# Constant setup folded into the projection block, with start-up loads, weight scaling and value-weight preparation reordered

A Trainium2 kernel in raw Bass, reviewed for correctness before it was run.

## The reference

~~~python
import numpy as np
import jax
import jax.numpy as jnp
def _softmax(x, axis=-1):
    return jax.nn.softmax(x, axis=axis)
def _gelu(x):
    return jax.nn.gelu(x, approximate=True)
def _silu(x):
    return jax.nn.silu(x)
def _sigmoid(x):
    return jax.nn.sigmoid(x)
def _layernorm(x, axis=-1, eps=1e-05):
    m = jnp.mean(x, axis=axis, keepdims=True)
    v = jnp.var(x, axis=axis, keepdims=True)
    return (x - m) / jnp.sqrt(v + eps)
def _scatter_add(tgt, idx, src, axis=0):
    return tgt.at[idx].add(src)
def _segment_sum(src, seg, n):
    return jax.ops.segment_sum(src, seg, n)
kernel_name = 'mk_seq_preln_d1_jaxref_r4_7a21b0'
def setup_inputs(seed: int=0):
    np.random.seed(seed)
    _w = jnp.asarray
    def _L0_attn_setup():
        import jax, jax.numpy as jnp
        import numpy as np
        N_EMBD = 256
        N_HEAD = 16
        HEAD = N_EMBD // N_HEAD
        key = jax.random.key(seed)
        ks = jax.random.split(key, 6)
        B, S = (4, 512)
        scale = 1.0 / np.sqrt(N_EMBD)
        return {'x': jax.random.normal(ks[0], (B, S, N_EMBD), dtype=jnp.float32), 'Wq': jax.random.normal(ks[1], (N_EMBD, N_EMBD), dtype=jnp.float32) * scale, 'Wk': jax.random.normal(ks[2], (N_EMBD, N_EMBD), dtype=jnp.float32) * scale, 'Wv': jax.random.normal(ks[3], (N_EMBD, N_EMBD), dtype=jnp.float32) * scale, 'Wo': jax.random.normal(ks[4], (N_EMBD, N_EMBD), dtype=jnp.float32) * scale, 'bo': jnp.zeros((N_EMBD,), dtype=jnp.float32)}
    _L0_attn_in = _L0_attn_setup()
    def _L0_ffn_setup():
        import jax, jax.numpy as jnp
        import numpy as np
        INT8_MAX = 127.0
        def _absmax_scale(x, axes):
            amax = jnp.max(jnp.abs(x), axis=axes, keepdims=True)
            return jnp.maximum(amax, 1e-12) / INT8_MAX
        key = jax.random.key(seed)
        k1, k2 = jax.random.split(key)
        lhs = jax.random.normal(k1, (4, 2048, 256), dtype=jnp.float32)
        rhs = jax.random.normal(k2, (256, 256), dtype=jnp.float32)
        return {'lhs': lhs, 'rhs': rhs}
    _L0_ffn_in = _L0_ffn_setup()
    _d = {'L0_attn_x': _L0_attn_in['x'], 'L0_attn_Wq': _L0_attn_in['Wq'], 'L0_attn_Wk': _L0_attn_in['Wk'], 'L0_attn_Wv': _L0_attn_in['Wv'], 'L0_attn_Wo': _L0_attn_in['Wo'], 'L0_attn_bo': _L0_attn_in['bo'], 'L0_ffn_rhs': _L0_ffn_in['rhs']}
    _x0 = _d['L0_attn_x']
    _d['L0_attn_x'] = jax.random.normal(jax.random.fold_in(jax.random.key(seed), 1), (4, 2048, 256), dtype=_x0.dtype)
    del _x0
    return _d
def reference(L0_attn_x, L0_attn_Wq, L0_attn_Wk, L0_attn_Wv, L0_attn_Wo, L0_attn_bo, L0_ffn_rhs):
    def _L0_attn_ref(x, Wq, Wk, Wv, Wo, bo):
        import jax, jax.numpy as jnp
        import numpy as np
        N_EMBD = 256
        N_HEAD = 16
        HEAD = N_EMBD // N_HEAD
        B, S, _ = x.shape
        def split_heads(t):
            return t.reshape(B, S, N_HEAD, HEAD).transpose(0, 2, 1, 3)
        q = split_heads(x @ Wq)
        k = split_heads(x @ Wk)
        v = split_heads(x @ Wv)
        scores = jnp.einsum('bhqd,bhkd->bhqk', q, k) * HEAD ** (-0.5)
        causal = jnp.tril(jnp.ones((S, S), dtype=bool))
        scores = jnp.where(causal, scores, -jnp.inf)
        weights = jax.nn.softmax(scores, axis=-1)
        out = jnp.einsum('bhqk,bhkd->bhqd', weights, v)
        out = out.transpose(0, 2, 1, 3).reshape(B, S, N_EMBD)
        return out @ Wo + bo
    def _L0_ffn_ref(lhs, rhs):
        import jax, jax.numpy as jnp
        import numpy as np
        INT8_MAX = 127.0
        def _absmax_scale(x, axes):
            amax = jnp.max(jnp.abs(x), axis=axes, keepdims=True)
            return jnp.maximum(amax, 1e-12) / INT8_MAX
        lhs_scale = _absmax_scale(lhs, (2,))
        rhs_scale = _absmax_scale(rhs, (0,))
        q_lhs = jnp.clip(jnp.round(lhs / lhs_scale), -INT8_MAX, INT8_MAX).astype(jnp.int8)
        q_rhs = jnp.clip(jnp.round(rhs / rhs_scale), -INT8_MAX, INT8_MAX).astype(jnp.int8)
        acc = jax.lax.dot_general(q_lhs, q_rhs, (((2,), (0,)), ((), ())), preferred_element_type=jnp.int32)
        return acc.astype(jnp.float32) * lhs_scale * rhs_scale
    x = L0_attn_x
    x = x + _L0_attn_ref(_layernorm(x, axis=-1), L0_attn_Wq, L0_attn_Wk, L0_attn_Wv, L0_attn_Wo, L0_attn_bo)
    x = x + _L0_ffn_ref(_layernorm(x, axis=-1), L0_ffn_rhs)
    return x
_drawn_inputs = setup_inputs
def setup_inputs(seed=0):
    import zlib
    import numpy as np
    out = dict(_drawn_inputs(seed))
    spreads = {'L0_attn_bo': (0.0, 0.1)}
    factors = {}
    for name, (base, spread) in spreads.items():
        noise = np.random.default_rng([zlib.crc32(name.encode()), seed]).standard_normal(out[name].shape)
        drawn = base * np.exp(spread * noise) if base else spread * noise
        out[name] = jnp.asarray(drawn.astype(out[name].dtype))
    for name, factor in factors.items():
        out[name] = (out[name] * factor).astype(out[name].dtype)
    return out
~~~

## The kernel before

This version passed the check below.

Parts that the change does not touch are left out, as marked.

~~~python
import concourse.bass as bass
from concourse import mybir
from contextlib import ExitStack
F32 = mybir.dt.float32
F16 = mybir.dt.float16
BF16 = mybir.dt.bfloat16
I32 = mybir.dt.int32
ALU = mybir.AluOpType
ACT = mybir.ActivationFunctionType
AX = mybir.AxisListType
B, S, D = 4, 2048, 256
H, DH = 16, 16
P = 128
CH = 512
NCH = S // CH
NC = B * NCH
TPC = CH // P
KC = D // P
G = 4
NG = H // G
ITS = B * NG
NT = S // P
VW = 288
VS = DH + 1
HROWS = 3 * DH
MPARTS = 2
SROWS = HROWS + MPARTS
HALF = 64
PARTS = 3
NEG = -3.0e38
EPS = 1e-5
MAGIC = 12582912.0
SCALE = float(DH) ** -0.5
WBOUND = 16.0
ONE = 32768.0
EXPONENT = 0x7F800000
TERMS = ((0, 0), (1, 0), (0, 1))
# ... lines 38 to 44 left out
STEPS = steps_of_iteration()
NSTEP = len(STEPS)
WIDE = [sum(n for _, _, n in parts) for _, parts in STEPS]
ON_DIAGONAL = [0, 1, 3, 2]
LAG = 3
PRING = 4
# ... lines 51 to 64 left out
KINDS = kinds_of_iteration()
DIAG = [([(0, 3, 0)], [384]), ([(1, 3, 0)], [384]), ([(0, 1, 0), (1, 1, 256)], [128, 384]),
# ... lines 67 to 76 left out
TURNS, TAIL = order_of_turns()
BEGUN = TAIL[0] + 1 + 12
RING = 3
ENDS = [k for k in range(NSTEP) if k + 1 == NSTEP or STEPS[k + 1][0] != STEPS[k][0]]
VALUES = [value_blocks(k) for k in range(NSTEP)]
BEFORE = (
# ... lines 83 to 92 left out
AHEAD = 9
# ... lines 94 to 99 left out
BLOCKS = [(k, block) for k in range(NSTEP) for block in range(len(VALUES[k]))]
BEHIND_SCORES = sum(len(VALUES[k]) for k in range(NSTEP - LAG, NSTEP))
# ... lines 102 to 109 left out
def build(nc, x, Wq, Wk, Wv, Wo, bo, Wf, out):
    x_t = x.rearrange("b s d -> (b s) d")
    out_t = out.rearrange("b s d -> (b s) d")
    def dram(name, shape, dt):
        return nc.dram_tensor(name, shape, dt, kind="Internal").ap()
# ... lines 115 to 118 left out
    with ExitStack() as ctx:
        PS = ctx.enter_context(nc.psum_tensor("psum", [P, 8, 512], F32))
        identf = ctx.enter_context(nc.sbuf_tensor("identf", [P, P], F32))
        identb = ctx.enter_context(nc.sbuf_tensor("identb", [P, P], BF16))
        identh = ctx.enter_context(nc.sbuf_tensor("identh", [P, P], F16))
        maskid = ctx.enter_context(nc.sbuf_tensor("maskid", [P, 2, P], BF16))
        mask = ctx.enter_context(nc.sbuf_tensor("mask", [P, 2, P], BF16))
        eps = ctx.enter_context(nc.sbuf_tensor("eps", [P, 1], F32))
        scale = ctx.enter_context(nc.sbuf_tensor("score_scale", [P, 1], F32))
        F = last_phase_buffers(nc, ctx)
        F.vback = ctx.enter_context(nc.sbuf_tensor("f_vback", [P, KC], F32))
        constants(nc, identf, identb, identh, maskid, mask, eps)
        with ExitStack() as inner:
            A = attention_buffers(nc, inner)
            M = max_pass_buffers(nc, inner)
            project(nc, x_t, Wq, Wk, Wv, qk_d, PS, identf, identh, maskid, mask, eps, scale, A, M, F)
            attend(nc, x_t, qk_d, u_d, r_d, o_d, out_t, PS, identf, identb, identh, maskid, mask, eps, scale, Wo, bo, Wf, A, M, F)
class Attention:
    pass
def attention_buffers(nc, ctx):
    A = Attention()
    A.Q = [ctx.enter_context(nc.sbuf_tensor(f"Q{p}", [P, 2, S], F16)) for p in range(2)]
    A.K = [ctx.enter_context(nc.sbuf_tensor(f"K{p}", [P, 2, S], F16)) for p in range(2)]
    A.V = ctx.enter_context(nc.sbuf_tensor("V", [P, B * NT, VW], F32))
    A.chunk_in = [[ctx.enter_context(nc.semaphore(f"chunk_in{p}{c}")) for c in range(NCH)] for p in range(2)]
    A.stored = [ctx.enter_context(nc.semaphore(f"stored{s}")) for s in range(2)]
    A.STORES = 16 * 2 * 2 * KC
    A.LOADS = 8
    return A
def load_attention(sp, A, qk_d, it, c):
    p = it % 2
    cols = slice(c * CH, (c + 1) * CH)
# ... lines 151 to 169 left out
def max_pass_buffers(nc, ctx):
    M = MaxPass()
    M.pmax = ctx.enter_context(nc.sbuf_tensor("pmax", [P, 2, 2, NT, 4], F32))
    M.pblk = ctx.enter_context(nc.sbuf_tensor("pblk", [P, 2, 2, NCH, 4], F32))
    M.negm = ctx.enter_context(nc.sbuf_tensor("negm", [P, G * NT], F32))
    M.mparts = ctx.enter_context(nc.sbuf_tensor("mparts", [P, MPARTS, G * NT], F16))
    M.mT = ctx.enter_context(nc.sbuf_tensor("mT", [P, P], F16))
    M.mx_ready = ctx.enter_context(nc.semaphore("mx_ready"))
    M.mx_free = ctx.enter_context(nc.semaphore("mx_free"))
    M.comb = ctx.enter_context(nc.semaphore("comb"))
    M.mp_ready = ctx.enter_context(nc.semaphore("mp_ready"))
    M.mT_ready = ctx.enter_context(nc.semaphore("mT_ready"))
    M.mrows_in = ctx.enter_context(nc.semaphore("mrows_in"))
# ... lines 183 to 186 left out
    return M
def max_turn_on_pe(nc, pe, n, PS, A, M, identh, maskid, mask):
    Q, K, mx_ready, mx_free, MB = A.Q, A.K, M.mx_ready, M.mx_free, M.MB
    def max_bank(it, kind, half, bank):
# ... lines 191 to 221 left out
    if kind is None:
        pe.wait_ge(M.mp_ready, it + 1)
        nc.tensor.transpose(PS[:, at, :].bitcast(F16)[:, 0:P],
                            M.mparts[:].rearrange("p x q -> p (x q)"), identh[:]).then_inc(mx_ready, 1)
        return
    for c in chunks_of(kind) - M.arrived[it]:
# ... lines 228 to 232 left out
def combine_maxima(nc, dve, it, M):
# ... lines 234 to 240 left out
    nc.vector.tensor_reduce(negm[:], pmax[:].rearrange("p f h q j -> p (f h q) j"), axis=AX.X, op=ALU.max,
                            negate=True).then_inc(comb, 1)
    dve.wait_ge(comb, it * COMB + 2)
    nc.vector.tensor_scalar(mparts[:, 0, :], negm[:], 1.0 / ONE, None, ALU.mult).then_inc(comb, 1)
# ... lines 245 to 247 left out
def take_maxima(nc, dve, it, PS, M):
# ... lines 249 to 251 left out
    dve.wait_ge(M.mx_ready, n + 1)
    nc.vector.tensor_copy(M.mT[:], PS[:, M.MB + 2 * (n % 2), :].bitcast(F16)[:, 0:P]).then_inc(M.mx_free, 1)
    dve.wait_ge(M.mx_free, n + 1)
    dve.sem_inc(M.mT_ready, 1)
# ... lines 256 to 279 left out
def last_phase_buffers(nc, ctx):
    def sb(name, shape, dt=F32):
        return ctx.enter_context(nc.sbuf_tensor("f_" + name, shape, dt))
    F = LastPhase()
# ... lines 284 to 291 left out
    F.x_in = [ctx.enter_context(nc.semaphore(f"f_x_in{s}")) for s in range(4)]
    F.group_u, F.group_r = (F.rs[s][:].rearrange("p k n -> p (k n)") for s in range(2))
    F.group_in, F.group_ready, F.group_out = (ctx.enter_context(nc.semaphore(n)) for n in
# ... lines 295 to 299 left out
ORDER = list(range(NC - NCH)) + list(reversed(range(NC - NCH, NC)))
WHOLE = ITS - NG
READY = NC - NCH
UNITS, DELAY, UNDER = 6, 3, 14
PERIODS = NC + DELAY + 2
ADDED = 0
INSIDE, BEHIND = (0, 1, 2, 3, 4, 5), (1, 5, 0, 2, 3, 4)
# ... lines 307 to 309 left out
def load_heads(sp, F, u_d, r_d, j, o, first, heads):
    s, b, c = j % 4, ORDER[j] // NCH, ORDER[j] % NCH
    rows = slice(first * DH, (first + heads) * DH)
    src = slice(b * H + o * (P // DH) + first, b * H + o * (P // DH) + first + heads)
    sp.dma_start(F.us[s][rows, o, :], u_d[src, 0:DH, c * CH:(c + 1) * CH]).then_inc(F.x_in[s], 16)
    inverses = r_d[src, c * CH:(c + 1) * CH].unsqueeze(1).to_broadcast([heads, DH, CH])
    sp.dma_start(F.rs[s][rows, o, :], inverses).then_inc(F.x_in[s], 16)
def load_last_phase(sp, F, x_t, u_d, r_d, o_d, j):
    s, b, c = j % 4, ORDER[j] // NCH, ORDER[j] % NCH
    for o in range(KC):
# ... lines 320 to 331 left out
def load_group(sp, F, u_d, r_d, gi):
    for half in range(2):
        rows, cols = slice(half * HALF, (half + 1) * HALF), slice(half * S // 2, (half + 1) * S // 2)
        heads = slice(gi * G, (gi + 1) * G)
        sp.dma_start(F.group_u[rows, :], u_d[heads, 0:DH, cols]).then_inc(F.group_in, 16)
        inverses = r_d[heads, cols].unsqueeze(1).to_broadcast([G, DH, S // 2])
        sp.dma_start(F.group_r[rows, :], inverses).then_inc(F.group_in, 16)
def store_group(sp, F, o_d, gi):
    sp.wait_ge(F.group_ready, gi + 1)
    for half in range(2):
        rows, cols = slice(half * HALF, (half + 1) * HALF), slice(half * S // 2, (half + 1) * S // 2)
        sp.dma_start(o_d[gi * G:(gi + 1) * G, :, cols], F.group_u[rows, :]).then_inc(F.group_out, 16)
def constants(nc, identf, identb, identh, maskid, mask, eps):
    with ExitStack() as ctx:
        set_ = ctx.enter_context(nc.semaphore("c_set"))
        done = ctx.enter_context(nc.semaphore("c_done"))
        block = ctx.enter_context(nc.Block())
        @block.gpsimd
        def _(pool):
            for m in (identf, identb, identh, maskid, mask):
                nc.gpsimd.memset(m[:], 0.0).then_inc(set_, 1)
            nc.gpsimd.memset(eps[:], EPS).then_inc(done, 1)
            pool.wait_ge(set_, 5)
            for m in (identf, identb, identh):
                nc.gpsimd.affine_select(out=m[:], in_=m[:], compare_op=ALU.not_equal, fill=1.0, base=0,
                                        pattern=[[-1, P]], channel_multiplier=1).then_inc(done, 1)
            for half in range(2):
                rows = slice(half * HALF, (half + 1) * HALF)
                pool.wait_ge(done, 4 + 4 * half)
                for i in range(2):
                    nc.gpsimd.affine_select(out=maskid[rows, i, :], in_=maskid[rows, i, :],
                                            compare_op=ALU.not_equal, fill=1.0, base=i * HALF,
                                            pattern=[[-1, P]], channel_multiplier=1).then_inc(done, 1)
                    nc.gpsimd.affine_select(out=mask[rows, i, :], in_=mask[rows, i, :], compare_op=ALU.is_ge,
                                            fill=NEG, base=i * HALF, pattern=[[-1, P]],
                                            channel_multiplier=1).then_inc(done, 1)
            pool.wait_ge(done, 12)
def project(nc, x_t, Wq, Wk, Wv, qk_d, PS, identf, identh, maskid, mask, eps, scale, A, M, F):
    ctx = ExitStack()
    with ctx:
        def sb(name, shape, dt=F32):
            return ctx.enter_context(nc.sbuf_tensor(name, shape, dt))
        def sem(name):
            return ctx.enter_context(nc.semaphore(name))
        xs, xn = F.xs[0:2], F.xs[2:4]
        xp = [F.us[s][:].rearrange("p k n -> p (k n)").bitcast(F16).rearrange("p (i t d) -> p i t d", i=2, t=TPC)
              for s in range(2)]
        xT = [F.rs[s][:].rearrange("p k n -> p (k n)").bitcast(F16).rearrange("p (i k n) -> p i k n", i=2, k=KC)
# ... lines 380 to 391 left out
        gmax = sb("gmax", [2, 1])
        gpow = sb("gpow", [2, 1])
        gdiag = sb("gdiag", [2, 2])
        ones2 = sb("ones2", [2, P])
        wpow = sb("wpow", [P, 2])
        winv = sb("winv_qk", [P, 2])
        w_in = sem("w_in")
        x_in = [sem(f"x_in{s}") for s in range(2)]
        fixed = sem("fixed")
        pmax_set = sem("pmax_set")
        wmax_ready = sem("wmax_ready")
        wmaxT = sem("wmaxT")
        pow_ready = sem("pow_ready")
# ... lines 405 to 427 left out
        QK = 2 * KC
        PLACES, FIRST, COMBINE = 6, 2, NC - 2
# ... lines 430 to 441 left out
        def _(sp):
            def load(n):
                sp.dma_start(xs[n % 2][:], x_t[n * CH:(n + 1) * CH, :]
                             .rearrange("(t p) d -> p t d", p=P)).then_inc(x_in[n % 2], 16)
            load(0)
            for t, src in zip(w, (Wq, Wk, Wv)):
                sp.dma_start(t[:], src.rearrange("(k p) n -> p k n", p=P)).then_inc(w_in, 16)
            load(1)
            for n in range(NC):
                b, c, s = n // NCH, n % NCH, n % 2
                if n + 2 < NC:
                    sp.wait_ge(xn_ready, 2 * n + 2)
                    load(n + 2)
                for i in range(2):
                    sp.wait_ge(lo_ready, n * QK + KC * (i + 1))
                    for p in range(2):
                        for o in range(KC):
                            heads = slice(b * H + o * (P // DH), b * H + (o + 1) * (P // DH))
                            sp.dma_start(qk_d[i][heads, p, :, c * CH:(c + 1) * CH],
                                         part[s][p][:, i * KC + o, :]).then_inc(stored[s], 16)
                    if n == COMBINE and i == 0:
                        max_rows(sp, A.Q, M, 0)
                if n < NCH:
                    if n == 0:
                        sp.wait_ge(fixed, 2)
                    sp.wait_ge(stored[s], (n // 2 + 1) * STORES)
                    load_attention(sp, A, qk_d, 0, n)
                elif n < 2 * NCH:
                    if n == NCH:
# ... lines 471 to 473 left out
        def _(pool):
            def constant_rows(k):
                for half in range(2):
                    rows = slice(half * HALF + 32, (half + 1) * HALF)
                    nc.gpsimd.memset(k[rows, :, :], ONE).then_inc(fixed, 1)
            def normalise(n):
                s = n % 2
                pool.wait_ge(rstd_ready, n + 1)
                pool.wait_ge(xn_ready, 2 * n)
                pool.wait_ge(xl_ready, 2 * n - 2)
                for t in range(TPC):
                    i = nc.gpsimd.tensor_scalar(xn[s][:, t, :], xs[s][:, t, :], nmean[s][:, t:t + 1],
                                                rstd[s][:, t:t + 1], ALU.add, ALU.mult)
                    if t % 2 == 1:
                        i.then_inc(xn_ready, 1)
            def low_rows(n):
                s = n % 2
                for half in range(2):
                    at = slice(2 * half, 2 * half + 2)
                    pool.wait_ge(xh_ready, 2 * n + half + 1)
                    if n >= 2 and half == 0:
                        pool.wait_ge(tposed, n - 1)
                    nc.gpsimd.tensor_tensor(xp[s][:, 1, at, :], xn[s][:, at, :], xp[s][:, 0, at, :],
                                            ALU.subtract).then_inc(xl_ready, 1)
            low_rows(0)
            low_rows(1)
            pool.wait_ge(xl_ready, 4)
            constant_rows(A.K[0])
            pool.wait_ge(fixed, 2)
            nc.gpsimd.memset(A.V[:, :, H * VS:VW], 0.0).then_inc(fixed, 1)
            nc.gpsimd.memset(A.V[:, :, 0:H * VS].rearrange("p k (h e) -> p k h e", e=VS)[:, :, :, DH], 1.0
                             ).then_inc(fixed, 1)
            pool.wait_ge(fixed, 4)
            normalise(2)
            low_rows(2)
            pool.wait_ge(xl_ready, 6)
            constant_rows(A.K[1])
            pool.wait_ge(fixed, 6)
            for n in range(3, NC):
                normalise(n)
                low_rows(n)
        @block.vector
        def _(dve):
            def statistics(n):
                s = n % 2
                dve.wait_ge(x_in[s], (n // 2 + 1) * 16)
                if n >= 2:
                    dve.wait_ge(xn_ready, 2 * n - 2)
                for t in range(TPC):
                    i = nc.vector.bn_stats(stats[s][:, t, :], xs[s][:, t, :])
# ... lines 524 to 534 left out
            def normalise(n):
                s = n % 2
                dve.wait_ge(rstd_ready, n + 1)
                for t in range(TPC):
                    i = nc.vector.tensor_scalar(xn[s][:, t, :], xs[s][:, t, :], nmean[s][:, t:t + 1],
                                                rstd[s][:, t:t + 1], ALU.add, ALU.mult)
                    if t % 2 == 1:
                        i.then_inc(xn_ready, 1)
            def low_part(n, j):
                s = n % 2
# ... lines 545 to 552 left out
                if n == COMBINE and place == 0:
                    combine_maxima(nc, dve, 0, M)
                if n == COMBINE and place == 2:
                    take_maxima(nc, dve, 0, PS, M)
            def scale_weights():
                nc.vector.memset(ones2[:], 1.0).then_inc(w_step, 1)
                dve.wait_ge(w_in, 48)
                for i in range(2):
                    m = nc.vector.tensor_reduce(wmax[:, i:i + 1], w[i][:].rearrange("p k n -> p (k n)"), axis=AX.X,
                                                op=ALU.max, apply_absolute_value=True)
                m.then_inc(wmax_ready, 1)
                dve.wait_ge(wmaxT, 1)
                nc.vector.tensor_reduce(gmax[:], PS[0:2, 7, 0:P], axis=AX.X, op=ALU.max).then_inc(w_step, 1)
                dve.wait_ge(w_step, 2)
                nc.vector.tensor_scalar(gmax[:], gmax[:], 1e-12, None, ALU.max).then_inc(w_step, 1)
                dve.wait_ge(w_step, 3)
                nc.vector.tensor_scalar(gpow[:].bitcast(I32), gmax[:].bitcast(I32), EXPONENT, None,
                                        ALU.bitwise_and).then_inc(w_step, 1)
                dve.wait_ge(w_step, 4)
                nc.vector.tensor_scalar(gdiag[:], identf[0:2, 0:2], gpow[:, 0:1], None,
                                        ALU.mult).then_inc(pow_ready, 1)
                dve.wait_ge(pow_spread, 1)
                nc.vector.tensor_scalar(wpow[:], PS[:, 7, 256:258], 1.0 / WBOUND, None, ALU.mult).then_inc(w_step, 1)
                dve.wait_ge(w_step, 5)
                nc.vector.reciprocal(winv[:], wpow[:]).then_inc(w_step, 1)
                nc.vector.scalar_tensor_tensor(out=scale[:], in0=wpow[:, 0:1], scalar=SCALE,
                                               in1=wpow[:, 1:2], op0=ALU.mult, op1=ALU.mult).then_inc(w_step, 1)
                dve.wait_ge(w_step, 6)
# ... lines 581 to 587 left out
                dve.wait_ge(w_step, 7)
            def scale_value_weight():
                dve.wait_ge(vT_raw, 1)
                of = PS[:, 6, :].rearrange("p (o r) -> p o r", o=KC)
                nc.vector.tensor_reduce(cmax[:], of, axis=AX.X, op=ALU.max,
                                        apply_absolute_value=True).then_inc(v_step, 1)
                dve.wait_ge(v_step, 1)
                nc.vector.tensor_scalar(cmax[:], cmax[:], 1e-12, None, ALU.max).then_inc(v_step, 1)
# ... lines 596 to 612 left out
            variance(0)
            nc.vector.memset(M.pmax[:], NEG).then_inc(pmax_set, 1)
            one_over_std(0)
            normalise(0)
            scale_weights()
            statistics(1)
            variance(1)
            dve.wait_ge(pmax_set, 1)
            one_over_std(1)
            normalise(1)
            scale_value_weight()
            for n in range(NC):
                low_part(n, 0)
                turns(n, 0)
                low_part(n, 1)
                turns(n, 1)
                low_part(n, 2)
                turns(n, 2)
                low_part(n, 3)
                turns(n, 3)
                if n + 2 < NC:
                    statistics(n + 2)
                    variance(n + 2)
                turns(n, 4)
                if n + 2 < NC:
                    one_over_std(n + 2)
                turns(n, 5)
        @block.scalar
        def _(act):
            def root(n):
                s = n % 2
                act.wait_ge(var_ready, n + 1)
                nc.scalar.activation(std[s][:], mv[s][:, :, 1], ACT.Sqrt, bias=eps[:, 0:1]).then_inc(std_ready, 1)
            def high_rows(n, half):
                s, at = n % 2, slice(2 * half, 2 * half + 2)
                act.wait_ge(xn_ready, 2 * n + half + 1)
                if n >= 2 and half == 0:
                    act.wait_ge(tposed, n - 1)
                nc.scalar.copy(xp[s][:, 0, at, :], xn[s][:, at, :]).then_inc(xh_ready, 1)
            def take_xT(n):
                act.wait_ge(tposed, n + 1)
                if n >= 2:
                    act.wait_ge(v_ready, (n - 1) * KC)
                for i in range(2):
                    nc.scalar.copy(xT[n % 2][:, i].rearrange("p k t -> p (k t)"),
                                   PS[:, i, :].bitcast(F16)).then_inc(xT_ready, 1)
            root(0)
            for half in range(2):
                high_rows(0, half)
            root(1)
            take_xT(0)
            for half in range(2):
                high_rows(1, half)
            act.wait_ge(vT_back, 1)
            nc.scalar.copy(wp[2][:].rearrange("p i k c -> p (i k c)"),
                           PS[:, 7, :].bitcast(F16)).then_inc(wv_ready, 1)
            for n in range(NC):
                s = n % 2
                for j in range(QK):
                    act.wait_ge(qk_ready, n * QK + j + 1)
                    if n >= 2 and j == 0:
                        act.wait_ge(stored[s], n // 2 * STORES)
                    nc.scalar.copy(part[s][0][:, j], PS[:, j, :]).then_inc(hi_ready, 1)
                    if j < 2 <= n + 1 < NC:
                        high_rows(n + 1, j)
                if n + 1 < NC:
                    take_xT(n + 1)
                else:
                    nc.scalar.preload_act_table_set("natural_log_exp_and_others")
                for j in range(KC):
                    if j == 1 and n + 2 < NC:
                        root(n + 2)
                    act.wait_ge(v_ready, n * KC + j + 1)
                    nc.scalar.copy(A.V[:, n * TPC + 2 * j:n * TPC + 2 * j + 2, 0:H * VS]
                                   .rearrange("p t (h e) -> p t h e", e=VS)[:, :, :, 0:DH],
                                   PS[:, 2 + j, :].rearrange("p (t h d) -> p t h d", h=H, d=DH)
                                   ).then_inc(v_taken, 1)
        @block.tensor
        def _(pe):
# ... lines 692 to 696 left out
            def transpose(n):
                s = n % 2
                pe.wait_ge(xl_ready, 2 * n + 2)
                if n >= 1:
                    pe.wait_ge(lo_ready, (n - 1) * QK + 2)
# ... lines 702 to 707 left out
                m.then_inc(tposed, 1)
            def value_weight(back):
                if not back:
                    for o in range(KC):
# ... lines 712 to 717 left out
                for i in range(2):
                    for k in range(KC):
                        for o in range(KC):
                            at = ((i * KC + k) * KC + o) * P
                            m = nc.tensor.transpose(PS[:, 7, :].bitcast(F16)[:, at:at + P],
                                                    vT[:, i, o, k * P:(k + 1) * P], identh[:])
                m.then_inc(vT_back, 1)
            pe.wait_ge(wmax_ready, 1)
            nc.tensor.transpose(PS[0:2, 7, 0:P], wmax[:], identf[:]).then_inc(wmaxT, 1)
            value_weight(False)
            transpose(0)
            pe.wait_ge(pow_ready, 1)
            nc.tensor.matmul(PS[:, 7, 256:258], ones2[:], gdiag[:], start=True, stop=True).then_inc(pow_spread, 1)
            for n in range(NC):
                s = n % 2
                pe.wait_ge(xT_ready, 2 * n + 1)
                for j in range(QK):
                    i, o = j // KC, j % KC
                    if n == 0 and o == 0:
                        pe.wait_ge(w_scaled, 2 * i + 2)
                    if n >= 1 and i == 1:
                        pe.wait_ge(v_taken, (n - 1) * KC + o + 1)
                    for of_w, of_x in TERMS:
                        if j == 0 and of_x == 1:
                            pe.wait_ge(xT_ready, 2 * n + 2)
                        for k in range(KC):
                            m = nc.tensor.matmul(PS[:, j, :], wp[i][:, of_w, k, o * P:(o + 1) * P],
                                                 xT[s][:, of_x, k, :], start=(of_w, of_x, k) == (0, 0, 0),
                                                 stop=(of_x, k) == (1, KC - 1))
                    m.then_inc(qk_ready, 1)
                    if n == 0 and j == 1:
                        value_weight(True)
                    turns(n, j)
                if n + 1 < NC:
                    transpose(n + 1)
                turns(n, 4)
                if n == 0:
                    pe.wait_ge(wv_ready, 1)
                for j in range(KC):
                    pe.wait_ge(lo_ready, n * QK + KC + j + 1)
                    for t in (2 * j, 2 * j + 1):
                        for of_w, of_x in TERMS:
# ... lines 760 to 767 left out
def attend(nc, x_t, qk_d, u_d, r_d, o_d, out_t, PS, identf, identb, identh, maskid, mask, eps, scale, Wo, bo, Wf, A, M, F):
    ctx = ExitStack()
    SN, sums, inv = F.SN, F.sums, F.inv
    with ctx:
        def sb(name, shape, dt=F32):
            return ctx.enter_context(nc.sbuf_tensor(name, shape, dt))
        def sem(name):
            return ctx.enter_context(nc.semaphore(name))
# ... lines 776 to 833 left out
        PIECES = [((NCH - 1 - i) * CH, CH) for i in range(NCH)]
        YB, TB, ZB = M.MB, M.MB + 2, M.MB + 2
# ... lines 836 to 853 left out
        SB, UB, MB = 0, RING, M.MB
        NS = G * NSTEP
        block = ctx.enter_context(nc.Block())
        @block.sync
        def _(sp):
# ... lines 859 to 863 left out
            def inverses_from(it):
                sp.wait_ge(inv_ready, it + 1)
                sp.dma_start(r_d[it * G:(it + 1) * G, :].rearrange("h (a n) -> (h a) n", n=SN),
                             inv[:]).then_inc(r_stored, 16)
            sp.dma_start(wf[:], Wf.rearrange("(k p) n -> p k n", p=P)).then_inc(w_in, 16)
            sp.dma_start(bo_in[:], bo.rearrange("(o n) -> o n", o=1)).then_inc(w_in, 16)
            sp.dma_start(F.wo[:], Wo.rearrange("(k p) n -> p k n", p=P)).then_inc(w_in, 16)
            for s in range(2):
                sp.wait_ge(A.stored[s], NC // 2 * A.STORES)
# ... lines 873 to 908 left out
            def last_inverses(i):
                cols, n, at = piece_of(i)
                sp.wait_ge(linv_ready, i + 1)
                sp.dma_start(r_d[(ITS - 1) * G:, cols].rearrange("h (a n) -> h a n", n=n),
                             linv[:, at]).then_inc(lr_stored, 16)
            def load(j):
                sp.wait_ge(x1_ready, j - 3)
                sp.wait_ge(F.group_out, min(WHOLE, (ORDER[j] // NCH + 1) * NG) * 32)
# ... lines 917 to 949 left out
        def _(pe):
            def scores(it, k, pair):
                c, parts = STEPS[k]
                for half in range(2):
# ... lines 954 to 962 left out
                    m.then_inc(s_ready, 1)
            def values(it, k, block):
                c, parts = STEPS[k]
                kb, at, to, n = VALUES[k][block]
# ... lines 967 to 980 left out
            def ffn_weight(stage):
                if stage == 0:
                    pe.wait_ge(w_in, 48)
                    for o in range(KC):
                        for k in range(KC):
# ... lines 986 to 1075 left out
        @block.scalar
        def _(act):
            by = nc.scalar.alloc_register("score_scale")
            nc.scalar.reg_load(by, scale[0:1, 0:1].bitcast(I32))
            def take(it, ci):
                n = it * NCH + ci
                act.wait_ge(p_free, it * NSTEP + ENDS[ci] + 1)
                if n >= 2:
                    act.wait_ge(u_stored[ci % 2], n // 2 * 16)
                nc.scalar.copy(ust[ci % 2][:], PS[:, UB, :]).then_inc(u_staged, 1)
            def over_scale(j, half):
                if half == 0:
                    act.wait_ge(over_ready, j + 1)
                for t in (2 * half, 2 * half + 1):
                    i = nc.scalar.activation(hn[j % 3][:, t, :], hn[j % 3][:, t, :], ACT.Copy,
# ... lines 1091 to 1093 left out
            def take_hT(j):
                act.wait_ge(hT_ps, j + 1)
                if j >= 2:
                    act.wait_ge(z_ready, j - 1)
                nc.scalar.copy(hT[j % 2][:].rearrange("p k t -> p (k t)"),
                               PS[:, TB, :].bitcast(BF16)).then_inc(hT_ready, 1)
            def log_of_variance(j):
                act.wait_ge(var_ready, j + 1)
                nc.scalar.activation(logvar[j % 2], mv[j % 2][:, :, 1], ACT.Ln, bias=eps[:, 0:1]).then_inc(log_ready, 1)
            def one_over_std(j):
                act.wait_ge(log_ready, j + 1)
                nc.scalar.activation(rstd[j % 4][:], logvar[j % 2], ACT.Exp, scale=-0.5).then_inc(rstd_ready, 1)
            def unit(p, u):
                if u in (0, 1) and 0 <= p - 2 < NC:
# ... lines 1108 to 1114 left out
            for it in range(ITS):
                for k, n in enumerate(WIDE):
                    g = it * NSTEP + k
                    if g == 0:
                        act.wait_ge(A.stored[0], NC // 2 * A.STORES)
                    if g == PRING - 2:
                        act.wait_ge(A.stored[1], NC // 2 * A.STORES)
                    for h in range(G):
                        if h == 2 and k - LAG in ENDS:
# ... lines 1124 to 1126 left out
                        i = it * NS + G * k + h
                        act.wait_ge(s_ready, i + 1)
                        if h == 0 and g >= PRING:
                            act.wait_ge(p_free, g - PRING + 1)
                        nc.scalar.activation(prob[g % PRING][:, h, 0:n], PS[:, SB + i % RING, 0:n],
                                             ACT.Exp, scale=by).then_inc(exp_done, 1)
                        if h % 2 == 1 and it + 1 == ITS:
                            for p, u in units_at(2 * k + h // 2):
# ... lines 1135 to 1139 left out
        @block.gpsimd
        def _(pool):
            def bias_parts():
                nc.gpsimd.memset(F.ones3[:], 1.0).then_inc(bo_parts, 1)
                pool.wait_ge(w_in, 48)
                for o in range(KC):
                    nc.gpsimd.tensor_scalar(wo[:, o, :], wo[:, o, :], F.vback[:, o:o + 1], 1.0, ALU.mult,
                                            ALU.mult).then_inc(wo_scaled, 1)
                for h in range(2):
                    nc.gpsimd.tensor_copy(bo_row[:, 0, h, :], bo_in[:]).then_inc(bo_parts, 1)
                pool.wait_ge(bo_parts, 3)
                nc.gpsimd.tensor_tensor(bo_rest[:], bo_in[:], bo_row[:, 0, 0, :], ALU.subtract).then_inc(bo_parts, 1)
                pool.wait_ge(bo_parts, 4)
                for h in range(2):
                    nc.gpsimd.tensor_copy(bo_row[:, 1, h, :], bo_rest[:]).then_inc(bo_parts, 1)
                pool.wait_ge(bo_parts, 6)
                for h in range(2):
                    nc.gpsimd.tensor_tensor(bo_row[:, 2, h, :], bo_rest[:], bo_row[:, 1, h, :],
                                            ALU.subtract).then_inc(bo_parts, 1)
            def divide(j):
                pool.wait_ge(x_in[j % 4], loaded(j))
                nc.gpsimd.tensor_tensor(us[j % 4][:], us[j % 4][:], rs[j % 4][:], ALU.mult).then_inc(oT_ready, 1)
            def normalise_group(gi):
                pool.wait_ge(F.group_in, (gi + 1) * 64)
                nc.gpsimd.tensor_tensor(F.group_u, F.group_u, F.group_r, ALU.mult).then_inc(F.group_ready, 1)
            def residual(j):
                pool.wait_ge(z_taken, 2 * j + 2)
                nc.gpsimd.tensor_tensor(tmp[j % 2][:], tmp[j % 2][:], x1[j % 4][:], ALU.add).then_inc(yo_ready, 1)
            def unit(p, third):
                if third == (0 if p < READY else 2) and READY <= p + 1 < UNDER:
# ... lines 1170 to 1175 left out
            for it in range(ITS):
                if it == 1:
                    bias_parts()
                for k, (c, parts) in enumerate(STEPS):
# ... lines 1180 to 1184 left out
                    if parts[0][0] < TPC * c:
                        continue
                    pool.wait_ge(exp_done, it * NS + G * k + G)
                    for _, at, _ in parts:
                        d = prob[(it * NSTEP + k) % PRING][:, :, at:at + P]
                        nc.gpsimd.affine_select(out=d, in_=d, compare_op=ALU.is_ge, fill=0.0, base=0,
                                                pattern=[[0, G], [1, P]], channel_multiplier=-1).then_inc(masked, 1)
            for p in range(UNDER, PERIODS):
                for third in range(3):
                    unit(p, third)
        @block.vector
        def _(dve):
# ... lines 1197 to 1201 left out
            def ffn_weight():
# ... lines 1203 to 1205 left out
                nc.vector.tensor_reduce(wamax[:], wf[:], axis=AX.X, op=ALU.max,
                                        apply_absolute_value=True).then_inc(wt, 1)
                dve.wait_ge(wt, 2)
                nc.vector.tensor_scalar(wscale[:], wamax[:], 1e-12, 1.0 / 127.0, ALU.max, ALU.mult).then_inc(wt, 1)
# ... lines 1210 to 1225 left out
            def add_x(j):
# ... lines 1227 to 1232 left out
                nc.vector.tensor_tensor(x1[j % 4][:].rearrange("p t d -> p (t d)"),
                                        PS[:, YB:YB + 2, :].rearrange("p b n -> p (b n)"),
                                        xs[j % 4][:].rearrange("p t d -> p (t d)"), ALU.add).then_inc(x1_ready, 1)
            def statistics(j):
                dve.wait_ge(x1_ready, j + 1)
                for t in range(TPC):
# ... lines 1239 to 1251 left out
            def row_maxima(j):
                dve.wait_ge(hn_ready, j + 1)
                nc.vector.tensor_reduce(amax[j % 4][:], hn[j % 3][:], axis=AX.X, op=ALU.max,
                                        apply_absolute_value=True).then_inc(amax_ready, 1)
            def row_scales(j):
                dve.wait_ge(amax_ready, j + 1)
# ... lines 1258 to 1323 left out
_INS = ['L0_attn_x', 'L0_attn_Wq', 'L0_attn_Wk', 'L0_attn_Wv', 'L0_attn_Wo', 'L0_attn_bo', 'L0_ffn_rhs']
def kernel(**inputs):
# ... lines 1326 to 1331 left out
    for name in _INS:
        a = _np.ascontiguousarray(inputs[name])
        arrays[f"in_{name}"] = a
        args.append(nc.dram_tensor(f"in_{name}", a.shape, _mybir.dt.from_np(a.dtype), kind="ExternalInput").ap())
    out = nc.dram_tensor("out_0", (B, S, D), F32, kind="ExternalOutput").ap()
# ... lines 1337 to 1340 left out
~~~

## The change

The version removes the separate block that built identities, masks and epsilon, and builds them at the head of the projection's GpSimd stream behind `c_set` and `c_done`, so other engines start at once. The query and key weights are scaled as soon as they have arrived. Most of the value-weight preparation moves behind the first chunk's query and key products. Input loads and statistics for later chunks are issued at new points so that DMA and VectorE work overlap better.

~~~diff
--- before.py
+++ after.py
@@ -126,13 +126,12 @@
         eps = ctx.enter_context(nc.sbuf_tensor("eps", [P, 1], F32))
         scale = ctx.enter_context(nc.sbuf_tensor("score_scale", [P, 1], F32))
         F = last_phase_buffers(nc, ctx)
         F.vback = ctx.enter_context(nc.sbuf_tensor("f_vback", [P, KC], F32))
-        constants(nc, identf, identb, identh, maskid, mask, eps)
         with ExitStack() as inner:
             A = attention_buffers(nc, inner)
             M = max_pass_buffers(nc, inner)
-            project(nc, x_t, Wq, Wk, Wv, qk_d, PS, identf, identh, maskid, mask, eps, scale, A, M, F)
+            project(nc, x_t, Wq, Wk, Wv, qk_d, PS, identf, identb, identh, maskid, mask, eps, scale, A, M, F)
             attend(nc, x_t, qk_d, u_d, r_d, o_d, out_t, PS, identf, identb, identh, maskid, mask, eps, scale, Wo, bo, Wf, A, M, F)
 class Attention:
     pass
 def attention_buffers(nc, ctx):
@@ -340,34 +339,29 @@
     sp.wait_ge(F.group_ready, gi + 1)
     for half in range(2):
         rows, cols = slice(half * HALF, (half + 1) * HALF), slice(half * S // 2, (half + 1) * S // 2)
         sp.dma_start(o_d[gi * G:(gi + 1) * G, :, cols], F.group_u[rows, :]).then_inc(F.group_out, 16)
-def constants(nc, identf, identb, identh, maskid, mask, eps):
-    with ExitStack() as ctx:
-        set_ = ctx.enter_context(nc.semaphore("c_set"))
-        done = ctx.enter_context(nc.semaphore("c_done"))
-        block = ctx.enter_context(nc.Block())
-        @block.gpsimd
-        def _(pool):
-            for m in (identf, identb, identh, maskid, mask):
-                nc.gpsimd.memset(m[:], 0.0).then_inc(set_, 1)
-            nc.gpsimd.memset(eps[:], EPS).then_inc(done, 1)
-            pool.wait_ge(set_, 5)
-            for m in (identf, identb, identh):
-                nc.gpsimd.affine_select(out=m[:], in_=m[:], compare_op=ALU.not_equal, fill=1.0, base=0,
-                                        pattern=[[-1, P]], channel_multiplier=1).then_inc(done, 1)
-            for half in range(2):
-                rows = slice(half * HALF, (half + 1) * HALF)
-                pool.wait_ge(done, 4 + 4 * half)
-                for i in range(2):
-                    nc.gpsimd.affine_select(out=maskid[rows, i, :], in_=maskid[rows, i, :],
-                                            compare_op=ALU.not_equal, fill=1.0, base=i * HALF,
-                                            pattern=[[-1, P]], channel_multiplier=1).then_inc(done, 1)
-                    nc.gpsimd.affine_select(out=mask[rows, i, :], in_=mask[rows, i, :], compare_op=ALU.is_ge,
-                                            fill=NEG, base=i * HALF, pattern=[[-1, P]],
-                                            channel_multiplier=1).then_inc(done, 1)
-            pool.wait_ge(done, 12)
-def project(nc, x_t, Wq, Wk, Wv, qk_d, PS, identf, identh, maskid, mask, eps, scale, A, M, F):
+def constants(nc, pool, identf, identb, identh, maskid, mask, eps, c_set, c_done):
+    nc.gpsimd.memset(eps[:], EPS).then_inc(c_done, 1)
+    for m in (identf, identh, identb, maskid, mask):
+        nc.gpsimd.memset(m[:], 0.0).then_inc(c_set, 1)
+    for k, m in enumerate((identf, identh, identb)):
+        pool.wait_ge(c_set, k + 1)
+        nc.gpsimd.affine_select(out=m[:], in_=m[:], compare_op=ALU.not_equal, fill=1.0, base=0,
+                                pattern=[[-1, P]], channel_multiplier=1).then_inc(c_done, 1)
+    pool.wait_ge(c_set, 5)
+    for half in range(2):
+        rows = slice(half * HALF, (half + 1) * HALF)
+        pool.wait_ge(c_done, 4 + 4 * half)
+        for i in range(2):
+            nc.gpsimd.affine_select(out=maskid[rows, i, :], in_=maskid[rows, i, :],
+                                    compare_op=ALU.not_equal, fill=1.0, base=i * HALF,
+                                    pattern=[[-1, P]], channel_multiplier=1).then_inc(c_done, 1)
+            nc.gpsimd.affine_select(out=mask[rows, i, :], in_=mask[rows, i, :], compare_op=ALU.is_ge,
+                                    fill=NEG, base=i * HALF, pattern=[[-1, P]],
+                                    channel_multiplier=1).then_inc(c_done, 1)
+    pool.wait_ge(c_done, 12)
+def project(nc, x_t, Wq, Wk, Wv, qk_d, PS, identf, identb, identh, maskid, mask, eps, scale, A, M, F):
     ctx = ExitStack()
     with ctx:
         def sb(name, shape, dt=F32):
             return ctx.enter_context(nc.sbuf_tensor(name, shape, dt))
@@ -394,8 +388,9 @@
         gdiag = sb("gdiag", [2, 2])
         ones2 = sb("ones2", [2, P])
         wpow = sb("wpow", [P, 2])
         winv = sb("winv_qk", [P, 2])
+        c_set, c_done = sem("c_set"), sem("c_done")
         w_in = sem("w_in")
         x_in = [sem(f"x_in{s}") for s in range(2)]
         fixed = sem("fixed")
         pmax_set = sem("pmax_set")
@@ -448,11 +443,11 @@
                 sp.dma_start(t[:], src.rearrange("(k p) n -> p k n", p=P)).then_inc(w_in, 16)
             load(1)
             for n in range(NC):
                 b, c, s = n // NCH, n % NCH, n % 2
-                if n + 2 < NC:
-                    sp.wait_ge(xn_ready, 2 * n + 2)
-                    load(n + 2)
+                if n == 0:
+                    sp.wait_ge(xn_ready, 2)
+                    load(2)
                 for i in range(2):
                     sp.wait_ge(lo_ready, n * QK + KC * (i + 1))
                     for p in range(2):
                         for o in range(KC):
@@ -460,8 +455,11 @@
                             sp.dma_start(qk_d[i][heads, p, :, c * CH:(c + 1) * CH],
                                          part[s][p][:, i * KC + o, :]).then_inc(stored[s], 16)
                     if n == COMBINE and i == 0:
                         max_rows(sp, A.Q, M, 0)
+                if n + 3 < NC:
+                    sp.wait_ge(xn_ready, 2 * n + 4)
+                    load(n + 3)
                 if n < NCH:
                     if n == 0:
                         sp.wait_ge(fixed, 2)
                     sp.wait_ge(stored[s], (n // 2 + 1) * STORES)
@@ -494,13 +492,14 @@
                     if n >= 2 and half == 0:
                         pool.wait_ge(tposed, n - 1)
                     nc.gpsimd.tensor_tensor(xp[s][:, 1, at, :], xn[s][:, at, :], xp[s][:, 0, at, :],
                                             ALU.subtract).then_inc(xl_ready, 1)
+            constants(nc, pool, identf, identb, identh, maskid, mask, eps, c_set, c_done)
             low_rows(0)
-            low_rows(1)
-            pool.wait_ge(xl_ready, 4)
+            pool.wait_ge(xl_ready, 2)
             constant_rows(A.K[0])
             pool.wait_ge(fixed, 2)
+            low_rows(1)
             nc.gpsimd.memset(A.V[:, :, H * VS:VW], 0.0).then_inc(fixed, 1)
             nc.gpsimd.memset(A.V[:, :, 0:H * VS].rearrange("p k (h e) -> p k h e", e=VS)[:, :, :, DH], 1.0
                              ).then_inc(fixed, 1)
             pool.wait_ge(fixed, 4)
@@ -555,9 +554,9 @@
                 if n == COMBINE and place == 2:
                     take_maxima(nc, dve, 0, PS, M)
             def scale_weights():
                 nc.vector.memset(ones2[:], 1.0).then_inc(w_step, 1)
-                dve.wait_ge(w_in, 48)
+                dve.wait_ge(w_in, 32)
                 for i in range(2):
                     m = nc.vector.tensor_reduce(wmax[:, i:i + 1], w[i][:].rearrange("p k n -> p (k n)"), axis=AX.X,
                                                 op=ALU.max, apply_absolute_value=True)
                 m.then_inc(wmax_ready, 1)
@@ -568,8 +567,9 @@
                 dve.wait_ge(w_step, 3)
                 nc.vector.tensor_scalar(gpow[:].bitcast(I32), gmax[:].bitcast(I32), EXPONENT, None,
                                         ALU.bitwise_and).then_inc(w_step, 1)
                 dve.wait_ge(w_step, 4)
+                dve.wait_ge(c_done, 2)
                 nc.vector.tensor_scalar(gdiag[:], identf[0:2, 0:2], gpow[:, 0:1], None,
                                         ALU.mult).then_inc(pow_ready, 1)
                 dve.wait_ge(pow_spread, 1)
                 nc.vector.tensor_scalar(wpow[:], PS[:, 7, 256:258], 1.0 / WBOUND, None, ALU.mult).then_inc(w_step, 1)
@@ -619,20 +619,22 @@
             variance(1)
             dve.wait_ge(pmax_set, 1)
             one_over_std(1)
             normalise(1)
-            scale_value_weight()
             for n in range(NC):
                 low_part(n, 0)
                 turns(n, 0)
                 low_part(n, 1)
                 turns(n, 1)
                 low_part(n, 2)
                 turns(n, 2)
                 low_part(n, 3)
+                if n == 0:
+                    scale_value_weight()
+                if n + 2 < NC:
+                    statistics(n + 2)
                 turns(n, 3)
                 if n + 2 < NC:
-                    statistics(n + 2)
                     variance(n + 2)
                 turns(n, 4)
                 if n + 2 < NC:
                     one_over_std(n + 2)
@@ -655,18 +657,16 @@
                     act.wait_ge(v_ready, (n - 1) * KC)
                 for i in range(2):
                     nc.scalar.copy(xT[n % 2][:, i].rearrange("p k t -> p (k t)"),
                                    PS[:, i, :].bitcast(F16)).then_inc(xT_ready, 1)
+            act.wait_ge(c_done, 1)
             root(0)
             for half in range(2):
                 high_rows(0, half)
+            take_xT(0)
             root(1)
-            take_xT(0)
             for half in range(2):
                 high_rows(1, half)
-            act.wait_ge(vT_back, 1)
-            nc.scalar.copy(wp[2][:].rearrange("p i k c -> p (i k c)"),
-                           PS[:, 7, :].bitcast(F16)).then_inc(wv_ready, 1)
             for n in range(NC):
                 s = n % 2
                 for j in range(QK):
                     act.wait_ge(qk_ready, n * QK + j + 1)
@@ -676,8 +676,12 @@
                     if j < 2 <= n + 1 < NC:
                         high_rows(n + 1, j)
                 if n + 1 < NC:
                     take_xT(n + 1)
+                    if n == 0:
+                        act.wait_ge(vT_back, 1)
+                        nc.scalar.copy(wp[2][:].rearrange("p i k c -> p (i k c)"),
+                                       PS[:, 7, :].bitcast(F16)).then_inc(wv_ready, 1)
                 else:
                     nc.scalar.preload_act_table_set("natural_log_exp_and_others")
                 for j in range(KC):
                     if j == 1 and n + 2 < NC:
@@ -721,14 +725,16 @@
                             at = ((i * KC + k) * KC + o) * P
                             m = nc.tensor.transpose(PS[:, 7, :].bitcast(F16)[:, at:at + P],
                                                     vT[:, i, o, k * P:(k + 1) * P], identh[:])
                 m.then_inc(vT_back, 1)
+            pe.wait_ge(c_done, 12)
             pe.wait_ge(wmax_ready, 1)
             nc.tensor.transpose(PS[0:2, 7, 0:P], wmax[:], identf[:]).then_inc(wmaxT, 1)
-            value_weight(False)
-            transpose(0)
             pe.wait_ge(pow_ready, 1)
             nc.tensor.matmul(PS[:, 7, 256:258], ones2[:], gdiag[:], start=True, stop=True).then_inc(pow_spread, 1)
+            transpose(0)
+            pe.wait_ge(w_in, 48)
+            value_weight(False)
             for n in range(NC):
                 s = n % 2
                 pe.wait_ge(xT_ready, 2 * n + 1)
                 for j in range(QK):
@@ -744,13 +750,13 @@
                             m = nc.tensor.matmul(PS[:, j, :], wp[i][:, of_w, k, o * P:(o + 1) * P],
                                                  xT[s][:, of_x, k, :], start=(of_w, of_x, k) == (0, 0, 0),
                                                  stop=(of_x, k) == (1, KC - 1))
                     m.then_inc(qk_ready, 1)
-                    if n == 0 and j == 1:
-                        value_weight(True)
                     turns(n, j)
                 if n + 1 < NC:
                     transpose(n + 1)
+                if n == 0:
+                    value_weight(True)
                 turns(n, 4)
                 if n == 0:
                     pe.wait_ge(wv_ready, 1)
                 for j in range(KC):
~~~

## The check

The check is the build for the chip, then a run in the instruction-level simulator with its race detector on. The run must end, and the outputs must be finite and agree with the reference within bounds. The ways it can end:

A. it passes
B. a data race: two accesses to the same memory (SBUF, PSUM or DRAM) that nothing orders, a PSUM bank conflict among them
C. a semaphore race: a wait that different increments can meet, or an increment or clear that is not ordered with a wait and can change what the wait sees
D. deadlock or hang: instructions wait on each other for ever, whether the build finds the cycle, the simulator stops, or the run times out
E. NaN or inf turns up in an output or on the way
F. wrong values: finite, but they differ from the reference by more than the check allows
G. a read of memory that was never written or still holds another tile's data, or an access out of bounds
H. the build refuses the kernel: no space, an operand or instruction that the hardware rules do not allow, or a check of the builder such as low-precision accumulation
I. the chip stops the program with an error

## The review, before the run

**Constants.** GpSimd alone increments `c_set` and `c_done`.
- `eps` is written first, so `act.wait_ge(c_done, 1)` covers `root(0)`.
- `identf` is the first select, so `dve.wait_ge(c_done, 2)` covers `gdiag`.
- The select loop waits for `k + 1` memsets in the same order identf, identh, identb.
- The counts are 1 + 3 + 4 + 4 = 12. PE waits for 12 before its first transpose, which also covers the masks. `identb` is used only after this block ends. Safe.

**Weights.** SP issues three DMAs back to back, `for t, src in zip(w, (Wq, Wk, Wv))`, each adding 16 to `w_in`. Nothing waits between them.
- The old `wait_ge(w_in, 48)` needed every increment, so it had one meaning.
- The new `dve.wait_ge(w_in, 32)` needs 32 of a possible 48. Wq + Wk meets it, but so do Wq + Wv, Wk + Wv, or partial counts from all three.
- The Trainium skill ("DMA: Bandwidth & Descriptors") says completion is not FIFO per issuing engine. It also says that in-flight DMAs sharing a semaphore can satisfy an intermediate count before the earlier one has landed.
- After this wait `tensor_reduce` reads `w[0]` and `w[1]`. Nothing else orders those reads after the Wk load.
- The visible code elsewhere avoids this: `x_in` per slot, `chunk_in` per chunk, `stored` per parity. In `attend`, three loads share `w_in` and the visible waits on it are for 48.

This wait deserves the least trust. A separate semaphore for Wv would make 32 unambiguous. PE's new `pe.wait_ge(w_in, 48)` before reading Wv is complete and safe.

**Input loads.** `load(n + 3)` overwrites slot `(n+1)%2` after `xn_ready >= 2n+4`, when chunk n+1 is normalised. Its earlier `x_in` count has been consumed, so only one load per slot semaphore is in flight. `load(2)` keeps its old condition. DVE's `statistics(n+2)` needs the load issued in SP's trip n-1. That load needs `lo_ready` 4n and `xn_ready` 2n+2, both reachable before that point. No cycle.

**Start-up order.**
- ACT's `take_xT(0)` waits for `tposed` 1. PE reaches it after `wmaxT`, `pow_ready` and `xl_ready` 2.
- DVE's `scale_weights` waits only on SP, PE and GpSimd, and not on `root(1)`. `high_rows(0)` precedes `take_xT(0)`. This closes.
- In trip 0, DVE finishes four low parts and then waits for `vT_raw`, which PE signalled before the loop.
- PE runs `transpose(1)` (needs `xl_ready` 4, `lo_ready` 2), then `value_weight(True)`. ACT takes `xT` 1 and then waits for `vT_back`. PE waits for `wv_ready` before the value products, and `root(2)` follows `v_ready` 1. No loop.

**PSUM.**
- Bank 7 holds the weight maxima, then the power spread, then the value-weight transposes. DVE's reads of the first two end before `w_scaled`, which PE waits for before bank 7 is reused. ACT's copy ends before `wv_ready`, which PE waits for.
- Bank 6 is read by DVE after `vT_raw`, and PE's back-transposes use the result.
- Banks 0 and 1 keep their `xT_ready` and `lo_ready` gates. Banks 2 and 3 keep their `lo_ready` and `v_taken` gates.
- Max-pass turns appear to begin at chunk `FIRST` = 2, after the value-weight work. The turn table is not shown.

**GpSimd rows.** `constant_rows(A.K[0])` follows `xl_ready` 2 and is closed by `fixed` 2 before any later increment, so SP's `wait_ge(fixed, 2)` still has one meaning. The K[1] rows follow `fixed` 4. Every buffer is still written before it is read.

**Numerics and build.** The arithmetic, shapes and dtypes are unchanged. No SBUF is added.

The remaining doubt is whether the detector treats three DMAs from one queue as ordered; if it does, this version passes.

Chances: A 25%, B 7%, C 61%, D 3%, E 1%, F 1%, G 1%, H 1%, I 0%.

Forecast: C

## The result

The version failed with a semaphore race.

~~~text
SemaphoreRace: DVE (I-578) waits for semaphore $125 w_in >= 32, which can be met by SP (I-53) (incremented it to 16), SP (I-54) (incremented it to 32) and also by SP (I-54) (incremented it to 32), SP (I-55) (incremented it to 48): on hardware the wait may pass after either.
~~~

## The repair

A later version passed the same check. Against the failing version:

~~~diff
--- before.py
+++ after.py
@@ -385,18 +385,19 @@
         wmax = sb("wmax_qk", [P, 2])
         gmax = sb("gmax", [2, 1])
         gpow = sb("gpow", [2, 1])
         gdiag = sb("gdiag", [2, 2])
         ones2 = sb("ones2", [2, P])
         wpow = sb("wpow", [P, 2])
         winv = sb("winv_qk", [P, 2])
         c_set, c_done = sem("c_set"), sem("c_done")
         w_in = sem("w_in")
+        wv_in = sem("wv_in")
         x_in = [sem(f"x_in{s}") for s in range(2)]
         fixed = sem("fixed")
         pmax_set = sem("pmax_set")
         wmax_ready = sem("wmax_ready")
         wmaxT = sem("wmaxT")
         pow_ready = sem("pow_ready")
         pow_spread = sem("pow_spread")
         w_step = sem("w_step")
         w_scaled = sem("w_scaled")
@@ -433,20 +434,20 @@
             if at >= before + 3:
                 return share(TAIL[0] + 1, BEGUN, at - before - 3, (NC - COMBINE) * PLACES - 3)
             return range(0)
         @block.sync
         def _(sp):
             def load(n):
                 sp.dma_start(xs[n % 2][:], x_t[n * CH:(n + 1) * CH, :]
                              .rearrange("(t p) d -> p t d", p=P)).then_inc(x_in[n % 2], 16)
             load(0)
-            for t, src in zip(w, (Wq, Wk, Wv)):
-                sp.dma_start(t[:], src.rearrange("(k p) n -> p k n", p=P)).then_inc(w_in, 16)
+            for t, src, there in zip(w, (Wq, Wk, Wv), (w_in, w_in, wv_in)):
+                sp.dma_start(t[:], src.rearrange("(k p) n -> p k n", p=P)).then_inc(there, 16)
             load(1)
             for n in range(NC):
                 b, c, s = n // NCH, n % NCH, n % 2
                 if n == 0:
                     sp.wait_ge(xn_ready, 2)
                     load(2)
                 for i in range(2):
                     sp.wait_ge(lo_ready, n * QK + KC * (i + 1))
                     for p in range(2):
@@ -726,19 +727,19 @@
                             m = nc.tensor.transpose(PS[:, 7, :].bitcast(F16)[:, at:at + P],
                                                     vT[:, i, o, k * P:(k + 1) * P], identh[:])
                 m.then_inc(vT_back, 1)
             pe.wait_ge(c_done, 12)
             pe.wait_ge(wmax_ready, 1)
             nc.tensor.transpose(PS[0:2, 7, 0:P], wmax[:], identf[:]).then_inc(wmaxT, 1)
             pe.wait_ge(pow_ready, 1)
             nc.tensor.matmul(PS[:, 7, 256:258], ones2[:], gdiag[:], start=True, stop=True).then_inc(pow_spread, 1)
             transpose(0)
-            pe.wait_ge(w_in, 48)
+            pe.wait_ge(wv_in, 16)
             value_weight(False)
             for n in range(NC):
                 s = n % 2
                 pe.wait_ge(xT_ready, 2 * n + 1)
                 for j in range(QK):
                     i, o = j // KC, j % KC
                     if n == 0 and o == 0:
                         pe.wait_ge(w_scaled, 2 * i + 2)
                     if n >= 1 and i == 1:
~~~

## Which parts matter

Each of these was run through the same check:

- only the part of the repair at lines 394 to 394 (from `x_in = [sem(f"x_in{s}") for s in range(2)]`) of the failing version: failed with a semaphore race, as before
- the repair without its part at lines 442 to 443 (from `for t, src in zip(w, (Wq, Wk, Wv)):`) of the failing version: failed with a semaphore race, as before
- the repair without its part at lines 735 to 735 (from `pe.wait_ge(w_in, 48)`) of the failing version: deadlocked ("DeadlockException: Deadlock detected! / simulate(): machine quiescent with 36 timeline(s) still parked — deadlock: /   core 0 I-1167: parked on SemWait { wait: SyncWait { sync_type: semaphore, id: 151, ant_name: Some("qk_ready"), wait_mode: sem_ge_imm, wait_value: Some(1), wait_reg: None }, receive_overhead_ns: 8 }")

## Why

The fault is a lowered wait on a semaphore whose increments did not change. In `project`, SP issues three loads with `for t, src in zip(w, (Wq, Wk, Wv)):`, and each ends in `.then_inc(w_in, 16)`. No wait stands between them, so all three can be in flight at once and the total is 48. The version before waited with `dve.wait_ge(w_in, 48)`. That value needs all three loads, so it has one meaning. The change made it `dve.wait_ge(w_in, 32)`, so that VectorE need not wait for Wv.

The value 32 is two loads out of three, but it does not say which two. The tool gives two ways to meet it: I-53 and I-54, or I-54 and I-55. These are the three SP increments in code order, taking the count to 16, 32 and 48, so they are the loads of Wq, Wk and Wv. In the second case the count is met by Wk and Wv, and Wq may still be on its way. The code after the wait assumes the first case. It reduces `w[0]` and `w[1]` into `wmax` at once, and nothing visible orders the reduction of `w[0]` after Wq's load in any other way.

The repair has three parts:

- `wv_in = sem("wv_in")` declares a second semaphore. Run alone it failed with a semaphore race as before, so the declaration by itself does nothing.
- The loop over `(w_in, w_in, wv_in)` moves Wv's increment to the new semaphore. Only Wq and Wk now feed `w_in`, its total is 32, and the unchanged DVE wait needs both. This line removes the race: without it the version failed with a semaphore race as before.
- `pe.wait_ge(wv_in, 16)` replaces `pe.wait_ge(w_in, 48)` ahead of `value_weight(False)`. It has nothing to do with the race itself, but it must go along with the loop.

The run without the third part deadlocked, and the counts show why. In code order, SP's loads come first and raise `w_in` to 32 at most. PE then reaches `pe.wait_ge(w_in, 48)`, which can never be met. PE's first `m.then_inc(qk_ready, 1)` stands after that wait, inside the loop over `n`. The printed parked instruction, I-1167, waits for `qk_ready` >= 1. That fits ACT's `act.wait_ge(qk_ready, n * QK + j + 1)` at n = 0, j = 0, but the message names no engine and some lines are left out. The waiter on `qk_ready` therefore waits for PE, and PE waits for a count that no instruction is left to supply.

The repair cures the fault and does not merely quiet the check. Each awaited value now equals the whole sum of its semaphore: 32 for Wq and Wk, 16 for Wv. VectorE still starts without waiting for Wv.

The rest of the change had no part in the failure. The constants in the GpSimd stream, the moved input loads, the moved statistics and the later value-weight work all stay in the repaired version, which passes. Restoring 48 on the DVE wait would also give it one meaning in this version, at the cost of the earlier start (not run).

The evidence does not settle whether the values would have been wrong in the simulator, since the failing run reports only the race.

## On a chip

It could do harm on a chip: the Trainium skill's page "DMA: Bandwidth & Descriptors" says that DMAs from one issuing engine need not complete in order, and that stale data was seen on trn2 when in-flight DMAs shared a semaphore and an intermediate count was awaited. Here `tensor_reduce` could take `wmax` from a Wq or Wk that has not fully landed. This kernel was not run on a chip, so how often that would happen is not shown.

## The review in hindsight

The review named the line, the mechanism and the letter. The deciding step was the count "32 of a possible 48", followed by listing which loads could supply it. One of its alternatives, Wk + Wv, is the pair the tool printed. It then noted that nothing else orders those reads after the Wk load; in the pair the tool printed, the load left out is Wq.

It left 25% on a pass because the detector might treat three DMAs from one queue as ordered. The tool's message settles that the detector does not. The kernel already pointed that way, as the review noted: `x_in` per slot, `chunk_in` per chunk and `stored` per parity keep transfers for different slots, chunks and parities on separate semaphores.

Its proposed cure, a separate semaphore for Wv, is the one that passed. It was stated incompletely. The review called `pe.wait_ge(w_in, 48)` safe, which is true of the failing version, but did not say that this wait must move with the increment. The run that kept it deadlocked, and the sum 16 + 16 = 32 < 48 shows that from the code.

## What to carry to other kernels

When a change lowers a wait so that an engine can start earlier, list every increment of its semaphore that can have been issued by that point. If the awaited value is less than their sum and no wait stands between the transfers, the count alone does not say which of them are done, even when one engine issued them all. Give the transfers awaited early a semaphore of their own. When an increment moves to another semaphore, recount every wait on the old one, because a wait above the new total deadlocks.
